# A change to a kernel

A Trainium2 kernel in raw Bass. Each change is traced through the code before it is run; then its result is given, and at the end why.

## The inputs

The reference program's inputs, by name, type and shape:

~~~text
x: float32 [4, 512, 512]
ctx_512: float32 [4, 512, 128]
mask_SxS2_bk1: bool [512, 512]
mask_BxS2_bf0: bool [4, 512]
g_xattn: float32 [1]
g_ffn: float32 [1]
L0_xattn_Wq: float32 [128, 128]
L0_xattn_bq: float32 [128]
L0_xattn_Wk: float32 [128, 128]
L0_xattn_bk: float32 [128]
L0_ffn_w_gate: float32 [512, 8]
L0_ffn_wi_0: float32 [8, 512, 256]
L0_ffn_wi_1: float32 [8, 512, 256]
L0_ffn_wo: float32 [8, 256, 512]
~~~

## The kernel

This version passes the check below. Parts that the changes do not touch are left out, as marked.

~~~python
from contextlib import ExitStack
import concourse.bass as bass
from concourse import mybir
F32 = mybir.dt.float32
BF16 = mybir.dt.bfloat16
I32 = mybir.dt.int32
U8 = mybir.dt.uint8
ALU = mybir.AluOpType
ACT = mybir.ActivationFunctionType
AX_X = mybir.AxisListType.X
P = 128
MASKED = -1e30
ALL_MASKED = -5e29
FAR_TILE = 512
RSQRT_MAGIC = 0x5F3759DF
EPS = 1e-5
TOP_K = 2
ROW_BUFS = 4
def dims(x, ctx, w_gate, wi_0):
    B, S, D = x.shape
    E, M = w_gate.shape[1], wi_0.shape[2]
    tokens = B * S
    return dict(
        B=B, S=S, D=D, H=ctx.shape[2], E=E, M=M, tokens=tokens, KT=S // P, NT=tokens // P,
        DC=D // P, MC=M // P, ROW=D + E,
        TILES=(TOP_K * tokens + E * (P - 1)) // P,
    )
def gated_attention_moe(nc, x, ctx_in, mask_st, mask_bt, g_attn, g_ffn, wq, bq, wk, bk,
                        w_gate, wi_0, wi_1, wo, out, rows):
    n = dims(x, ctx_in, w_gate, wi_0)
    B, S, D, H, E, M = (n[k] for k in ("B", "S", "D", "H", "E", "M"))
    tokens, KT, NT, DC, MC, ROW, TILES = (n[k] for k in ("tokens", "KT", "NT", "DC", "MC", "ROW", "TILES"))
    scale = float(H) ** -0.5
    PAIRS = TOP_K * NT
    LOOPS = (TILES - 3) // ROW_BUFS
    assert H == P and D == 512 and M == 256 and 1 + LOOPS * ROW_BUFS + 2 == TILES
    with ExitStack() as ctx:
        def sb(name, shape, dt=F32):
            return ctx.enter_context(nc.sbuf_tensor(name, shape, dt))
        def sem(name):
            return ctx.enter_context(nc.semaphore(name))
        bank = [ctx.enter_context(nc.psum_tensor(f"bank{i}", [P, 512], F32)) for i in range(8)]
        ident = sb("ident", [P, P])
        ident_h = sb("ident_h", [P, P], BF16)
# ... lines 45 to 54 left out
        pad_row = sb("pad_row", [P, 1])
        zero_rows = sb("zero_rows", [P, ROW])
        wqk = sb("wqk", [P, 2, P])
        wqkT = sb("wqkT", [P, 2, P])
        bqk = sb("bqk", [P, 2])
        gates = sb("gates", [P, 2])
        tgates = sb("tgates", [P, 2])
        wg_sb = sb("wg_sb", [P, DC, E])
        wi_sb = sb("wi_sb", [P, E, DC, 2 * M])
        wo_sb = sb("wo_sb", [P, E, MC, D])
        m8 = sb("m8", [P, KT, S], U8)
        kp8 = sb("kp8", [B, S], U8)
        mask_s = sb("mask_s", [P, KT, S], BF16)
        mask_b = sb("mask_b", [B, S], BF16)
        x_sb = sb("x_sb", [P, B, KT, S])
        c_sb = sb("c_sb", [P, B, KT, P])
        cT = sb("cT", [P, S])
        qkT = sb("qkT", [P, 2, 2, S])
        prob = sb("prob", [P, 2, KT, S])
        xn = sb("xn", [P, 2, KT, D])
        xnT = sb("xnT", [P, 2, DC, P])
        stats = sb("stats", [P, 8, 6])
        mv = sb("mv", [P, 2, NT, 2])
        veps = sb("veps", [P, 2, NT])
        guess = sb("guess", [P, 2, NT])
        tmp = sb("tmp", [P, 2, NT])
        rstd = sb("rstd", [P, 2, NT])
        shift = sb("shift", [P, NT])
        smax = sb("smax", [P, NT])
        esc = sb("esc", [P, NT])
        ebi = sb("ebi", [P, NT])
        esum = sb("esum", [P, NT])
        live = sb("live", [P, NT])
        coef = sb("coef", [P, NT])
        logit = sb("logit", [P, NT, E])
        cand = sb("cand", [P, NT, E])
        eq = sb("eq", [P, NT, E])
        best = sb("best", [P, 2, NT])
        which = sb("which", [P, NT])
        gap = sb("gap", [P, NT])
        tgap = sb("tgap", [P, NT])
        share = sb("share", [P, 2, NT])
        wparts = sb("wparts", [P, 2, NT, E])
        wtok = sb("wtok", [P, NT, E])
        chose = sb("chose", [P, TOP_K, NT, E])
        chosen = sb("chosen", [P, E, NT], BF16)
        total = sb("total", [P, E, NT])
        incl = sb("incl", [P, E * NT])
# ... lines 103 to 112 left out
        hi_i = sb("hi_i", [P, PAIRS], I32)
        hi = sb("hi", [P, PAIRS])
        lo = sb("lo", [P, PAIRS])
        offset = sb("offset", [P, PAIRS])
        row_f = sb("row_f", [P, TILES])
        slot_row = sb("slot_row", [P, TILES], I32)
        cmp_t = old_c[:, PAIRS * E:PAIRS * E + TILES * E].rearrange("p (t e) -> p t e", e=E)
        eid = sb("eid", [P, TILES])
        eid_i = sb("eid_i", [P, TILES], I32)
        is_exp = old_c[:, (PAIRS + TILES) * E:(PAIRS + 2 * TILES) * E].rearrange("p (t e) -> p t e", e=E)
        gidx = sb("gidx", [P, ROW_BUFS], I32)
        sidx = sb("sidx", [P, 2], I32)
        xg = xn[:, :, :, :].rearrange("p a k d -> p (a k d)")[:, 0:ROW_BUFS * ROW]\
            .rearrange("p (q n) -> p q n", q=ROW_BUFS)
        old_prob = prob[:, :, :, :].rearrange("p a k d -> p (a k d)")
        def reuse(start, width):
            return old_prob[:, start:start + 2 * width].rearrange("p (a n) -> p a n", a=2)
        at_lane = old_prob[:, 0:PAIRS * P // 2].bitcast(BF16).rearrange("p (c l) -> p c l", l=P)
        old_x = x_sb[:, 0].rearrange("p k d -> p (k d)")
        at_tile = old_x[:, 0:PAIRS * TILES // 2].bitcast(BF16).rearrange("p (c t) -> p c t", t=TILES)
        tile_val = x_sb[:, 1].rearrange("p k d -> p (k d)")[:, 0:PAIRS * TILES].bitcast(BF16)\
            .rearrange("p (c a t) -> p c a t", a=2, t=TILES)
        xgT = reuse(0, D)
        y_sb = reuse(2 * D, D)
# ... lines 137 to 143 left out
        ps_xT = bank[6]
        ps_logit = bank[7]
        ps_within, ps_total, ps_slot = bank[0], bank[1], bank[4]
        ps_h, ps_gT, ps_iT, ps_y = bank[0:2], bank[2:4], bank[4:6], bank[6:8]
# ... lines 148 to 154 left out
        s_const = sem("constants_made")
# ... lines 156 to 171 left out
        s_dve = sem("dve_step")
        s_aff = sem("exp_operands_ready")
        s_e = sem("exp_done")
        s_x1 = sem("x1_done")
        s_gs = sem("rsqrt_guessed")
        s_sh = sem("norm_operands_ready")
        s_shv = sem("last_norm_operands_ready")
        s_xn = sem("xn_done")
        s_xT = sem("xn_transposed")
        s_xTc = sem("xnT_copied")
        s_lg = sem("logits_made")
        s_best = sem("top2_found")
        s_gap = sem("gap_ready")
        s_tgap = sem("gap_squashed")
        s_wt = sem("token_weights_ready")
        s_x1st = [sem(f"x1_stored_{b}") for b in range(B)]
        s_xnst = [sem(f"xn_stored_{i}") for i in range(2)]
        s_wst = sem("token_weights_stored")
        s_zst = sem("padding_stored")
        s_ch = sem("chosen_ready")
        s_rank = sem("ranks_made")
        s_lo = sem("slots_ready")
        s_at = sem("pair_tiles_placed")
        s_off = sem("pair_offsets_placed")
        s_oh = sem("lane_onehots_ready")
# ... lines 197 to 212 left out
        s_si = sem("scatter_index_ready")
        s_pass = sem("waits_passed")
        block = ctx.enter_context(nc.Block())
        out_v = out[0:tokens, :].rearrange("(b k p) d -> b p k d", b=B, p=P)
        xn_v = rows[0:tokens, 0:D].rearrange("(b k p) d -> b p k d", b=B, p=P)
        wt_v = rows[0:tokens, D:ROW].rearrange("(i p) e -> p i e", p=P)
        NORM_GROUPS = [(KT * b, KT * (b + 1)) for b in range(B - 1)] + [(NT - KT, NT - 2)]
        def await_x1(eng, b, k):
            eng.wait_ge(s_x1, KT * b + k + 1)
        def tiles(t, b):
            return t[:, b * KT:(b + 1) * KT]
        @block.sync
        def _(sp):
            half = KT // 2
            x0 = x[0].rearrange("(k p) d -> p k d", p=P)
            for b in range(B):
                sp.dma_start(c_sb[:, b], ctx_in[b].rearrange("(k p) h -> p k h", p=P)).then_inc(s_c[b], 16)
                if b == 0:
                    for i in range(2):
                        sp.dma_start(x_sb[:, 0, i * half:(i + 1) * half], x0[:, i * half:(i + 1) * half, :])\
                          .then_inc(s_x[i], 16)
                    sp.dma_start(m8[:, :, :], mask_st.rearrange("(k p) t -> p k t", p=P)).then_inc(s_m8, 16)
                else:
                    sp.dma_start(x_sb[:, b], x[b].rearrange("(k p) d -> p k d", p=P)).then_inc(s_x[b + 1], 16)
            for e in range(E):
                sp.dma_start(wi_sb[:, e, :, 0:M], wi_0[e].rearrange("(c p) m -> p c m", p=P)).then_inc(s_big, 16)
                sp.dma_start(wi_sb[:, e, :, M:2 * M], wi_1[e].rearrange("(c p) m -> p c m", p=P)).then_inc(s_big, 16)
                sp.dma_start(wo_sb[:, e, :, :], wo[e].rearrange("(c p) d -> p c d", p=P)).then_inc(s_big, 16)
            for b in range(B):
                await_x1(sp, b, KT - 1)
                sp.dma_start(out_v[b], x_sb[:, b]).then_inc(s_x1st[b], 16)
                sp.wait_ge(s_xn, KT * (b + 1))
                sp.dma_start(xn_v[b], xn[:, b % 2]).then_inc(s_xnst[b % 2], 16)
        @block.gpsimd
        def _(pool):
            step = [0]
            def link(ins):
                step[0] += 1
                ins.then_inc(s_pool, 1)
                pool.wait_ge(s_pool, step[0])
            def eye(t, pattern, fill=1.0, compare=ALU.not_equal):
                return pool.affine_select(out=t, in_=t, compare_op=compare, fill=fill, base=0, pattern=pattern,
                                          channel_multiplier=-1)
            pool.memset(batch_sel[:, :, :], 0.0)
            pool.memset(ident_h[:, :], 0.0)
            link(pool.memset(ident[:, :], 0.0))
            eye(ident[:, :], [[1, P]]).then_inc(s_const, 1)
            eye(ident_h[:, :], [[1, P]])
            eye(batch_sel[:, :, :], [[1, B], [0, P]]).then_inc(s_const, 1)
            pool.dma_start(kp8[:, :], mask_bt).then_inc(s_kp, 16)
            pool.dma_start(gates[:, 0:1], g_attn.partition_broadcast(P)).then_inc(s_gl, 16)
            pool.dma_start(gates[:, 1:2], g_ffn.partition_broadcast(P)).then_inc(s_gl, 16)
            pool.iota(expert_m[:, :], [[1, E]], base=-E, channel_multiplier=0, allow_small_or_imprecise_dtypes=True)
            link(pool.memset(upper[:, :], 1.0))
            eye(upper[:, :], [[1, P]], fill=0.0, compare=ALU.is_gt)
# ... lines 268 to 278 left out
            for g, (a, z) in enumerate(NORM_GROUPS):
# ... lines 280 to 286 left out
                link(pool.tensor_tensor(t, mv[:, 1, a:z, 0], rstd[:, 1, a:z], ALU.mult))
                pool.tensor_scalar(shift[:, a:z], t, -1.0, None, ALU.mult).then_inc(s_sh, 1)
            full = [P, NT, E]
            pool.wait_ge(s_best, 1)
            pool.tensor_tensor(gap[:, :], best[:, 0, :], best[:, 1, :], ALU.subtract).then_inc(s_gap, 1)
            pool.wait_ge(s_tgap, 1)
            for c, sign in enumerate((0.5, -0.5)):
                link(pool.tensor_scalar(share[:, c, :], tgap[:, :], sign, 0.5, ALU.mult, ALU.add))
# ... lines 295 to 297 left out
            pool.tensor_tensor(wtok[:, :, :], wparts[:, 0], wparts[:, 1], ALU.add).then_inc(s_wt, 1)
            pt = [P, PAIRS, TILES]
            pool.wait_ge(s_lo, 1)
            pool.wait_ge(s_x1st[1], 16)
            pool.wait_ge(s_xn, 2 * KT)
            pool.tensor_tensor(tile_val[:, :, 0, :], at_tile[:, :, :],
                               pair_tile[:, :, :].rearrange("p c i -> p (c i)").unsqueeze(2).to_broadcast(pt),
                               ALU.mult).then_inc(s_at, 1)
            pool.wait_ge(s_slot, 1)
            pool.wait_ge(s_zst, 32)
            pool.wait_ge(s_wst, 16)
            for i in range(2):
                pool.wait_ge(s_xnst[i], 16 * (B // 2))
            for b in range(B):
                pool.wait_ge(s_x1st[b], 16)
            def waited():
                pool.sem_inc(s_pass, 1)
            def gather(kk, r):
                q = r % ROW_BUFS
                pool.tensor_copy(gidx[:, q:q + 1], slot_row[:, bass.ds(ROW_BUFS * kk + r, 1)]).then_inc(s_gi, 1)
                pool.wait_ge(s_gi, ROW_BUFS * kk + r + 1)
                waited()
                pool.indirect_dma_start(xg[:, q, :], None, rows,
                                        bass.IndirectOffsetOnAxis(ap=gidx[:, q:q + 1], axis=0)).then_inc(s_g[q], 16)
            def scatter(kk, r):
                q = r % 2
                pool.tensor_copy(sidx[:, q:q + 1], slot_row[:, bass.ds(ROW_BUFS * kk + r, 1)]).then_inc(s_si, 1)
                pool.wait_ge(s_si, ROW_BUFS * kk + r + 1)
                pool.wait_ge(s_yc, ROW_BUFS * kk + r + 1)
                waited()
                pool.indirect_dma_start(out, bass.IndirectOffsetOnAxis(ap=sidx[:, q:q + 1], axis=0), y_sb[:, q, :],
                                        None, compute_op=ALU.add).then_inc(s_sct, 16)
                pool.wait_ge(s_sct, 16 * (ROW_BUFS * kk + r + 1))
# ... lines 331 to 342 left out
        def _(act):
# ... lines 344 to 346 left out
            act.dma_start(bqk[:, 1:2], bk.rearrange("(o a) -> o a", a=1)).then_inc(s_w, 16)
            act.dma_start(wg_sb[:, :, :], w_gate.rearrange("(c p) e -> p c e", p=P)).then_inc(s_w, 16)
            def project_out(b):
                act.wait_ge(s_cT, b + 1)
                if b >= 1:
                    act.wait_ge(s_k, b)
                act.activation(cT[:, :], ps_cT[:, :], ACT.Copy).then_inc(s_cTc, 1)
                if b >= 2:
                    act.wait_ge(s_sc, KT * (b - 1))
                act.wait_ge(s_q, b + 1)
                act.activation(qkT[:, b % 2, 0, :], ps_q[:, :], ACT.Identity, bias=bqk[:, 0:1]).then_inc(s_qc, 1)
                act.wait_ge(s_k, b + 1)
                act.activation(qkT[:, b % 2, 1, :], ps_k[:, :], ACT.Identity, bias=bqk[:, 1:2]).then_inc(s_kc, 1)
            def exp(b, k):
                i = KT * b + k
                act.wait_ge(s_aff, i + 1)
                act.activation(prob[:, b % 2, k, :], prob[:, b % 2, k, :], ACT.Exp, scale=esc[:, i:i + 1],
                               bias=ebi[:, i:i + 1], accum_out=esum[:, i:i + 1]).then_inc(s_e, 1)
            def norm(i):
                b, k = i // KT, i % KT
                if i == NT - 2:
                    act.wait_ge(s_shv, 1)
                elif k == 0:
                    act.wait_ge(s_sh, b + 1)
                    if b >= 2:
                        act.wait_ge(s_xnst[b % 2], 16 * (b // 2))
                        act.wait_ge(s_xT, KT * (b - 1))
                act.activation(xn[:, b % 2, k, :], x_sb[:, b, k, :], ACT.Identity,
                               scale=rstd[:, 1, i:i + 1], bias=shift[:, i:i + 1]).then_inc(s_xn, 1)
            def turned(i):
                act.wait_ge(s_xT, i + 1)
                if i >= 2:
                    act.wait_ge(s_lg, i - 1)
                act.activation(xnT[:, i % 2].rearrange("p c t -> p (c t)"), ps_xT[:, :], ACT.Copy).then_inc(s_xTc, 1)
            act.wait_ge(s_wT, 1)
            act.activation(wqkT[:, :, :].rearrange("p a o -> p (a o)"), ps_xT[:, 0:2 * P], ACT.Copy).then_inc(s_wTc, 1)
            act.wait_ge(s_w, 16 * 5)
            project_out(0)
            act.wait_ge(s_kp, 16)
            act.activation(mask_b[:, :], kp8[:, :], ACT.Copy, scale=MASKED).then_inc(s_mb, 1)
            act.wait_ge(s_m8, 16)
            for k in range(KT):
                act.activation(mask_s[:, k, :], m8[:, k, :], ACT.Copy, scale=MASKED).then_inc(s_ms, 1)
            act.wait_ge(s_gl, 32)
            act.activation(tgates[:, :], gates[:, :], ACT.Tanh).then_inc(s_tg, 1)
            for b in range(B + 2):
                if b + 1 < B:
                    project_out(b + 1)
                for k in range(KT):
                    if b < B:
                        exp(b, k)
                    i = KT * (b - 2) + k
                    if i >= 0:
                        norm(i)
                    if i >= 1:
                        turned(i - 1)
            turned(NT - 1)
            act.wait_ge(s_gap, 1)
            act.activation(tgap[:, :], gap[:, :], ACT.Tanh, scale=0.5).then_inc(s_tgap, 1)
            act.wait_ge(s_wt, 1)
            act.dma_start(wt_v, wtok[:, :, :]).then_inc(s_wst, 16)
            def rows_out(kk, r):
                j = ROW_BUFS * kk + r
                act.wait_ge(s_gT, j + 1)
                if r >= 2:
                    act.wait_ge(s_h, j - 1)
                act.activation(xgT[:, r % 2, :], ps_gT[r % 2][:, :], ACT.Copy).then_inc(s_gTc, 1)
            def silu(kk, r):
                j = ROW_BUFS * kk + r
                act.wait_ge(s_h, j + 1)
                if r >= 2:
                    act.wait_ge(s_in, j - 1)
                act.activation(gate[:, r % 2, :], ps_h[r % 2][:, 0:M], ACT.Silu).then_inc(s_gate, 1)
# ... lines 420 to 430 left out
        def _(pe):
            pe.wait_ge(s_w, 16 * 5)
            pe.wait_ge(s_const, 1)
            for i in range(2):
                last = pe.transpose(ps_xT[:, i * P:(i + 1) * P], wqk[:, i, :], ident[:, :])
            last.then_inc(s_wT, 1)
            def project(b):
                pe.wait_ge(s_c[b], 16)
                if b >= 1:
                    pe.wait_ge(s_kc, b)
                for k in range(KT):
                    last = pe.transpose(ps_cT[:, k * P:(k + 1) * P], c_sb[:, b, k, :], ident[:, :])
                last.then_inc(s_cT, 1)
                pe.wait_ge(s_cTc, b + 1)
                if b == 0:
                    pe.wait_ge(s_wTc, 1)
                if b >= 1:
                    pe.wait_ge(s_qc, b)
                pe.matmul(ps_q[:, :], wqkT[:, 0, :], cT[:, :], start=True, stop=True).then_inc(s_q, 1)
                pe.matmul(ps_k[:, :], wqkT[:, 1, :], cT[:, :], start=True, stop=True).then_inc(s_k, 1)
            def score(i):
                b, k = i // KT, i % KT
                if k == 0:
                    pe.wait_ge(s_qc, b + 1)
                    pe.wait_ge(s_kc, b + 1)
                if i >= 2:
                    pe.wait_ge(s_t1, i - 1)
                pe.matmul(ps_score[i % 2][:, :], qkT[:, b % 2, 0, k * P:(k + 1) * P], qkT[:, b % 2, 1, :],
                          start=True, stop=True)
                if i == 0:
                    pe.wait_ge(s_const, 2)
                    pe.wait_ge(s_mb, 1)
                if i < KT:
                    pe.wait_ge(s_ms, i + 1)
                if i >= 2:
                    pe.wait_ge(s_t2, i - 1)
                pe.matmul(ps_mask[i % 2][:, :], ident_h[:, :], mask_s[:, k, :], start=True, stop=False)
                pe.matmul(ps_mask[i % 2][:, :], batch_sel[:, b, :], mask_b[:, :], start=False, stop=True)\
                  .then_inc(s_sc, 1)
            def turn(i):
                b, k = i // KT, i % KT
                pe.wait_ge(s_xn, i + 1)
                if i >= 1:
                    pe.wait_ge(s_xTc, i)
                else:
                    pe.wait_ge(s_wTc, 1)
                for c in range(DC):
                    last = pe.transpose(ps_xT[:, c * P:(c + 1) * P], xn[:, b % 2, k, c * P:(c + 1) * P], ident[:, :])
                last.then_inc(s_xT, 1)
            def route(i):
                pe.wait_ge(s_xTc, i + 1)
                for c in range(DC):
                    last = pe.matmul(ps_logit[:, i * E:(i + 1) * E], xnT[:, i % 2, c, :], wg_sb[:, c, :],
                                     start=(c == 0), stop=(c == DC - 1))
                last.then_inc(s_lg, 1)
            project(0)
            score(0)
            score(1)
            for b in range(B + 2):
                if b + 1 < B:
                    project(b + 1)
                for k in range(KT):
                    i = KT * b + k
                    if i + 2 < NT:
                        score(i + 2)
                    if b >= 2:
                        turn(i - 2 * KT)
                    if i > 2 * KT:
                        route(i - 2 * KT - 1)
            route(NT - 1)
            pe.wait_ge(s_bconst, 1)
            pe.wait_ge(s_ch, 1)
            ch = chosen[:, :, :].rearrange("p e i -> p (e i)")
            pe.matmul(ps_total[:, 0:E * NT], ones[:, :], ch, start=True, stop=True)
            pe.matmul(ps_within[:, 0:E * NT], upper[:, :], ch, start=True, stop=True).then_inc(s_rank, 1)
            pe.wait_ge(s_at, 1)
            pe.wait_ge(s_off, 1)
            for j in range(PAIRS):
                if j % 8 == 0:
                    pe.wait_ge(s_oh, j // 8 + 1)
                last = pe.matmul(ps_slot[:, 0:2 * TILES], at_lane[:, j, :],
                                 tile_val[:, j].rearrange("p a t -> p (a t)"),
                                 start=(j == 0), stop=(j == PAIRS - 1))
            last.then_inc(s_sl, 1)
            def rows_turn(kk, r):
                j = ROW_BUFS * kk + r
                pe.wait_ge(s_g[r % ROW_BUFS], 16 * (kk + r // ROW_BUFS + 1))
                if r >= 2:
                    pe.wait_ge(s_gTc, j - 1)
                for c in range(DC):
                    last = pe.transpose(ps_gT[r % 2][:, c * P:(c + 1) * P],
                                        xg[:, r % ROW_BUFS, c * P:(c + 1) * P], ident[:, :])
                last.then_inc(s_gT, 1)
            def expert(kk, r):
                return pe.value_load(eid_i[0:1, bass.ds(ROW_BUFS * kk + r, 1)], min_val=0, max_val=E - 1)
            def hidden(kk, r, e):
                j = ROW_BUFS * kk + r
                pe.wait_ge(s_gTc, j + 1)
                if r >= 2:
                    pe.wait_ge(s_in, j - 1)
                for c in range(DC):
                    last = pe.matmul(ps_h[r % 2][:, :], xgT[:, r % 2, c * P:(c + 1) * P],
                                     wi_sb[:, bass.ds(e, 1), c, :], start=(c == 0), stop=(c == DC - 1))
                last.then_inc(s_h, 1)
            def inter_turn(kk, r):
                j = ROW_BUFS * kk + r
                pe.wait_ge(s_in, j + 1)
                if r >= 2:
                    pe.wait_ge(s_iTc, j - 1)
                for c in range(MC):
                    last = pe.transpose(ps_iT[r % 2][:, c * P:(c + 1) * P], inter[:, r % 2, c * P:(c + 1) * P],
                                        ident[:, :])
                last.then_inc(s_iT, 1)
            def down(kk, r, e):
                j = ROW_BUFS * kk + r
                pe.wait_ge(s_iTc, j + 1)
                if r >= 2:
                    pe.wait_ge(s_yc, j - 1)
                for c in range(MC):
                    last = pe.matmul(ps_y[r % 2][:, :], interT[:, r % 2, c * P:(c + 1) * P],
                                     wo_sb[:, bass.ds(e, 1), c, :], start=(c == 0), stop=(c == MC - 1))
                last.then_inc(s_y, 1)
            pe.wait_ge(s_big, 16 * 3 * E)
            pe.wait_ge(s_eid, 1)
            rows_turn(0, 0)
            hidden(0, 0, expert(0, 0))
            rows_turn(0, 1)
            inter_turn(0, 0)
            def step_tile(kk, r, last=False):
                hidden(kk, r, expert(kk, r))
                if not last:
                    rows_turn(kk, r + 1)
                down(kk, r - 1, expert(kk, r - 1))
                inter_turn(kk, r)
            step_tile(0, 1)
            with pe.Fori(0, LOOPS) as kk:
                for r in range(2, 2 + ROW_BUFS):
                    step_tile(kk, r)
            step_tile(0, TILES - 1, last=True)
            down(0, TILES - 1, expert(0, TILES - 1))
        @block.vector
        def _(dve):
            steps = [0]
            def link(ins):
                steps[0] += 1
                ins.then_inc(s_dve, 1)
                dve.wait_ge(s_dve, steps[0])
            def bcast(ap, shape):
                return ap.to_broadcast(shape)
            def statistics(norm, i):
                link(dve.bn_stats(stats[:, i % 8, :], x_sb[:, i // KT, i % KT, :]))
                return dve.bn_aggr(mv[:, norm, i, :], stats[:, i % 8, :])
            def guessed(norm, a, z):
                v, y = veps[:, norm, a:z], guess[:, norm, a:z]
                link(dve.tensor_scalar(v, mv[:, norm, a:z, 1], EPS, None, ALU.add))
                link(dve.tensor_scalar(y.bitcast(I32), v.bitcast(I32), 1, None, ALU.arith_shift_right))
                return dve.tensor_scalar(y.bitcast(I32), y.bitcast(I32), -1.0, float(RSQRT_MAGIC), ALU.mult, ALU.add)
            def newton(norm, a, z):
                v, y, t = veps[:, norm, a:z], guess[:, norm, a:z], tmp[:, norm, a:z]
                for n in range(3):
                    link(dve.tensor_tensor(t, y, y, ALU.mult))
                    link(dve.scalar_tensor_tensor(out=t, in0=t, scalar=-0.5, in1=v, op0=ALU.mult, op1=ALU.mult))
                    link(dve.scalar_tensor_tensor(out=rstd[:, norm, a:z] if n == 2 else y, in0=t, scalar=1.5, in1=y,
                                                  op0=ALU.add, op1=ALU.mult))
            def first_rstd(a, z):
                link(guessed(0, a, z))
                newton(0, a, z)
                link(dve.tensor_scalar(esc[:, a:z], rstd[:, 0, a:z], scale, None, ALU.mult))
            def first_stats(i):
                b, k = i // KT, i % KT
                if b > 0 and k == 0:
                    dve.wait_ge(s_x[b + 1], 16)
                elif b == 0 and k % (KT // 2) == 0:
                    dve.wait_ge(s_x[k // (KT // 2)], 16)
                return statistics(0, i)
            def attend(b, k):
                i = KT * b + k
                dve.wait_ge(s_sc, i + 1)
                s = prob[:, b % 2, k, :]
                if b >= 2 and k == 0:
                    await_x1(dve, b - 2, KT - 1)
                dve.scalar_tensor_tensor(out=s, in0=x_sb[:, b, k, :], scalar=mv[:, 0, i, 0:1],
                                         in1=ps_score[i % 2][:, :], op0=ALU.subtract,
                                         op1=ALU.mult).then_inc(s_t1, 1)
                dve.wait_ge(s_t1, i + 1)
                dve.tensor_tensor_reduce(s, s, ps_mask[i % 2][:, :], 1.0, -3e38, ALU.add, ALU.max,
                                         smax[:, i:i + 1]).then_inc(s_t2, 1)
                dve.wait_ge(s_t2, i + 1)
                dve.scalar_tensor_tensor(out=ebi[:, i:i + 1], in0=smax[:, i:i + 1], scalar=-1.0,
                                         in1=esc[:, i:i + 1], op0=ALU.mult, op1=ALU.mult).then_inc(s_aff, 1)
            def coefficients(b):
                lv, cf = tiles(live, b), tiles(coef, b)
                link(dve.tensor_scalar(lv, tiles(smax, b), ALL_MASKED, None, ALU.is_gt))
                dve.wait_ge(s_e, KT * (b + 1))
                link(dve.tensor_tensor(cf, tiles(esum, b), lv, ALU.mult))
                link(dve.reciprocal(cf, cf))
                if b == 0:
                    dve.wait_ge(s_tg, 1)
                link(dve.scalar_tensor_tensor(out=cf, in0=cf, scalar=tgates[:, 0:1], in1=lv, op0=ALU.mult,
                                              op1=ALU.mult))
            def residual(b, k):
                i = KT * b + k
                dve.scalar_tensor_tensor(out=x_sb[:, b, k, :], in0=prob[:, b % 2, k, :], scalar=coef[:, i:i + 1],
                                         in1=x_sb[:, b, k, :], op0=ALU.mult, op1=ALU.add).then_inc(s_x1, 1)
                await_x1(dve, b, k)
                return statistics(1, i)
            for i in range(2 * KT):
                last = first_stats(i)
            link(last)
            first_rstd(0, 2 * KT)
            for k in range(KT):
                attend(0, k)
                for i in (2 * KT + 2 * k, 2 * KT + 2 * k + 1):
                    last = first_stats(i)
            link(last)
            first_rstd(2 * KT, NT)
            for b in range(1, B):
# ... lines 648 to 661 left out
            link(guessed(1, NT - 2, NT))
            newton(1, NT - 2, NT)
            dve.scalar_tensor_tensor(out=shift[:, NT - 2:NT], in0=mv[:, 1, NT - 2:NT, 0], scalar=-1.0,
                                     in1=rstd[:, 1, NT - 2:NT], op0=ALU.mult, op1=ALU.mult).then_inc(s_shv, 1)
            dve.wait_ge(s_bconst, 1)
            dve.wait_ge(s_lg, NT)
            link(dve.tensor_copy(logit[:, :, :].rearrange("p i e -> p (i e)"), ps_logit[:, 0:NT * E]))
            full = [P, NT, E]
            em = bcast(expert_m[:, :].unsqueeze(1), full)
            for c in range(TOP_K):
                one = chose[:, c]
                link(dve.tensor_reduce(best[:, c, :], logit[:, :, :], AX_X, ALU.max))
                link(dve.tensor_tensor(eq[:, :, :], logit[:, :, :], bcast(best[:, c, :].unsqueeze(2), full),
                                       ALU.is_equal))
                link(dve.tensor_tensor(cand[:, :, :], eq[:, :, :], em, ALU.mult))
                link(dve.tensor_reduce(which[:, :], cand[:, :, :], AX_X, ALU.min))
                ins = dve.tensor_tensor(one, em, bcast(which[:, :].unsqueeze(2), full), ALU.is_equal)
                if c == 0:
                    link(ins)
# ... lines 681 to 715 left out
            dve.wait_ge(s_x1st[0], 16)
            dve.wait_ge(s_xn, KT)
            dve.tensor_tensor(at_tile[:, :, :], bcast(tile_far[:, :].unsqueeze(1), pt),
                              bcast(hi[:, :].unsqueeze(2), pt), ALU.is_equal).then_inc(s_lo, 1)
            link(dve.tensor_scalar(offset[:, :], lo[:, :], -1.0, lane[:, 0:1], ALU.mult, ALU.add))
            dve.wait_ge(s_x1st[1], 16)
            dve.wait_ge(s_xn, 2 * KT)
            dve.wait_ge(s_lo, 1)
            dve.tensor_tensor(tile_val[:, :, 1, :], at_tile[:, :, :], bcast(offset[:, :].unsqueeze(2), pt),
                              ALU.mult).then_inc(s_off, 1)
            for a in range(0, PAIRS, 8):
                dve.tensor_tensor(at_lane[:, a:a + 8, :], bcast(lane_row[:, :].unsqueeze(1), pl),
                                  bcast(lo[:, a:a + 8].unsqueeze(2), pl), ALU.is_equal).then_inc(s_oh, 1)
            te = [P, TILES, E]
            link(dve.tensor_tensor(cmp_t[:, :, :], bcast(tile_row[:, :].unsqueeze(2), te),
                                   bcast(tend[:, :].unsqueeze(1), te), ALU.is_ge))
            link(dve.tensor_reduce(eid[:, :], cmp_t[:, :, :], AX_X, ALU.add))
            link(dve.tensor_scalar(eid[:, :], eid[:, :], float(E - 1), None, ALU.min))
# ... lines 734 to 741 left out
            def slot_weight(kk, r):
                j = ROW_BUFS * kk + r
                q = r % ROW_BUFS
                dve.wait_ge(s_g[q], 16 * (kk + r // ROW_BUFS + 1))
                dve.scalar_tensor_tensor(out=wdump[:, r % 2, :], in0=xg[:, q, D:ROW], scalar=1.0,
                                         in1=is_exp[:, bass.ds(j, 1), :].rearrange("p a e -> p (a e)"),
                                         op0=ALU.mult, op1=ALU.mult,
                                         accum_out=wslot[:, r % 2:r % 2 + 1]).then_inc(s_ws, 1)
            def combine(kk, r):
                j = ROW_BUFS * kk + r
                dve.wait_ge(s_ws, j + 1)
                dve.wait_ge(s_gate, j + 1)
                if r >= 2:
                    dve.wait_ge(s_iT, j - 1)
                dve.scalar_tensor_tensor(out=inter[:, r % 2, :], in0=gate[:, r % 2, :], scalar=wslot[:, r % 2:r % 2 + 1],
                                         in1=ps_h[r % 2][:, M:2 * M], op0=ALU.mult, op1=ALU.mult).then_inc(s_in, 1)
            def inter_out(kk, r):
                j = ROW_BUFS * kk + r
                dve.wait_ge(s_iT, j + 1)
                if r >= 2:
                    dve.wait_ge(s_y, j - 1)
                dve.tensor_copy(interT[:, r % 2, :], ps_iT[r % 2][:, 0:M]).then_inc(s_iTc, 1)
            def y_out(kk, r):
                j = ROW_BUFS * kk + r
                dve.wait_ge(s_y, j + 1)
                if r >= 2:
                    dve.wait_ge(s_sct, 16 * (j - 1))
                dve.tensor_copy(y_sb[:, r % 2, :], ps_y[r % 2][:, :]).then_inc(s_yc, 1)
            slot_weight(0, 0)
            combine(0, 0)
            inter_out(0, 0)
            def step_tile(kk, r):
                slot_weight(kk, r)
                combine(kk, r)
                y_out(kk, r - 1)
                inter_out(kk, r)
# ... lines 778 to 783 left out
_INS = ['x', 'ctx_512', 'mask_SxS2_bk1', 'mask_BxS2_bf0', 'g_xattn', 'g_ffn', 'L0_xattn_Wq', 'L0_xattn_bq',
        'L0_xattn_Wk', 'L0_xattn_bk', 'L0_ffn_w_gate', 'L0_ffn_wi_0', 'L0_ffn_wi_1', 'L0_ffn_wo']
def kernel(**inputs):
# ... lines 787 to 792 left out
    for name in _INS:
        a = _np.ascontiguousarray(inputs[name])
        arrays[f"in_{name}_dram"] = a
        args.append(nc.dram_tensor(f"in_{name}_dram", a.shape, _mybir.dt.from_np(a.dtype), kind="ExternalInput").ap())
    B, S, D = inputs['x'].shape
    E = inputs['L0_ffn_w_gate'].shape[1]
    out = nc.dram_tensor("out_0_dram", (B * S + P, D), F32, kind="ExternalOutput").ap()
    rows = nc.dram_tensor("normed_rows", (B * S + P, D + E), F32, kind="Internal").ap()
# ... lines 801 to 804 left out
~~~

## The check

Each version is built for the chip and then run in the instruction-level simulator with its race detector on. The run must end, and the outputs must be finite and agree with the reference within bounds. A version can fail by a data race, a semaphore race, a deadlock, NaN or inf, wrong values, a read of memory that it has not written, or a refusal by the build. The simulator fills memory that was never written with NaN and refuses most reads of bytes that still belong to an earlier tile.

## Change 1, to the kernel above

~~~diff
--- before.py
+++ after.py
@@ -16,6 +16,7 @@
 EPS = 1e-5
 TOP_K = 2
 ROW_BUFS = 4
+SOFT_BUFS = 3
 def dims(x, ctx, w_gate, wi_0):
     B, S, D = x.shape
     E, M = w_gate.shape[1], wi_0.shape[2]
@@ -60,6 +61,8 @@
         gates = sb("gates", [P, 2])
         tgates = sb("tgates", [P, 2])
         wg_sb = sb("wg_sb", [P, DC, E])
+        wgc = sb("wgc", [P, DC, E])
+        mean_of = sb("mean_of", [P, P])
         wi_sb = sb("wi_sb", [P, E, DC, 2 * M])
         wo_sb = sb("wo_sb", [P, E, MC, D])
         m8 = sb("m8", [P, KT, S], U8)
@@ -70,9 +73,8 @@
         c_sb = sb("c_sb", [P, B, KT, P])
         cT = sb("cT", [P, S])
         qkT = sb("qkT", [P, 2, 2, S])
-        prob = sb("prob", [P, 2, KT, S])
-        xn = sb("xn", [P, 2, KT, D])
-        xnT = sb("xnT", [P, 2, DC, P])
+        prob = sb("prob", [P, SOFT_BUFS, KT, S])
+        x1T = sb("x1T", [P, 2, DC, P])
         stats = sb("stats", [P, 8, 6])
         mv = sb("mv", [P, 2, NT, 2])
         veps = sb("veps", [P, 2, NT])
@@ -93,6 +95,7 @@
         which = sb("which", [P, NT])
         gap = sb("gap", [P, NT])
         tgap = sb("tgap", [P, NT])
+        table_trial = sb("table_trial", [P, 1])
         share = sb("share", [P, 2, NT])
         wparts = sb("wparts", [P, 2, NT, E])
         wtok = sb("wtok", [P, NT, E])
@@ -122,12 +125,12 @@
         is_exp = old_c[:, (PAIRS + TILES) * E:(PAIRS + 2 * TILES) * E].rearrange("p (t e) -> p t e", e=E)
         gidx = sb("gidx", [P, ROW_BUFS], I32)
         sidx = sb("sidx", [P, 2], I32)
-        xg = xn[:, :, :, :].rearrange("p a k d -> p (a k d)")[:, 0:ROW_BUFS * ROW]\
-            .rearrange("p (q n) -> p q n", q=ROW_BUFS)
         old_prob = prob[:, :, :, :].rearrange("p a k d -> p (a k d)")
+        xg_end = ROW_BUFS * ROW
+        xg = old_prob[:, 0:xg_end].rearrange("p (q n) -> p q n", q=ROW_BUFS)
         def reuse(start, width):
-            return old_prob[:, start:start + 2 * width].rearrange("p (a n) -> p a n", a=2)
-        at_lane = old_prob[:, 0:PAIRS * P // 2].bitcast(BF16).rearrange("p (c l) -> p c l", l=P)
+            return old_prob[:, xg_end + start:xg_end + start + 2 * width].rearrange("p (a n) -> p a n", a=2)
+        at_lane = old_prob[:, KT * S:KT * S + PAIRS * P // 2].bitcast(BF16).rearrange("p (c l) -> p c l", l=P)
         old_x = x_sb[:, 0].rearrange("p k d -> p (k d)")
         at_tile = old_x[:, 0:PAIRS * TILES // 2].bitcast(BF16).rearrange("p (c t) -> p c t", t=TILES)
         tile_val = x_sb[:, 1].rearrange("p k d -> p (k d)")[:, 0:PAIRS * TILES].bitcast(BF16)\
@@ -175,17 +178,19 @@
         s_x1 = sem("x1_done")
         s_gs = sem("rsqrt_guessed")
         s_sh = sem("norm_operands_ready")
+        s_cm = sem("router_means_made")
+        s_wgc = sem("router_weights_centred")
         s_shv = sem("last_norm_operands_ready")
         s_xn = sem("xn_done")
-        s_xT = sem("xn_transposed")
-        s_xTc = sem("xnT_copied")
+        s_xT = sem("x1_transposed")
+        s_xTc = sem("x1T_copied")
         s_lg = sem("logits_made")
         s_best = sem("top2_found")
         s_gap = sem("gap_ready")
         s_tgap = sem("gap_squashed")
         s_wt = sem("token_weights_ready")
         s_x1st = [sem(f"x1_stored_{b}") for b in range(B)]
-        s_xnst = [sem(f"xn_stored_{i}") for i in range(2)]
+        s_xnst = [sem(f"xn_stored_{b}") for b in range(B)]
         s_wst = sem("token_weights_stored")
         s_zst = sem("padding_stored")
         s_ch = sem("chosen_ready")
@@ -216,6 +221,7 @@
         out_v = out[0:tokens, :].rearrange("(b k p) d -> b p k d", b=B, p=P)
         xn_v = rows[0:tokens, 0:D].rearrange("(b k p) d -> b p k d", b=B, p=P)
         wt_v = rows[0:tokens, D:ROW].rearrange("(i p) e -> p i e", p=P)
+        LAG = KT + 2
         NORM_GROUPS = [(KT * b, KT * (b + 1)) for b in range(B - 1)] + [(NT - KT, NT - 2)]
         def await_x1(eng, b, k):
             eng.wait_ge(s_x1, KT * b + k + 1)
@@ -242,7 +248,7 @@
                 await_x1(sp, b, KT - 1)
                 sp.dma_start(out_v[b], x_sb[:, b]).then_inc(s_x1st[b], 16)
                 sp.wait_ge(s_xn, KT * (b + 1))
-                sp.dma_start(xn_v[b], xn[:, b % 2]).then_inc(s_xnst[b % 2], 16)
+                sp.dma_start(xn_v[b], prob[:, b % SOFT_BUFS]).then_inc(s_xnst[b], 16)
         @block.gpsimd
         def _(pool):
             step = [0]
@@ -257,6 +263,7 @@
             pool.memset(ident_h[:, :], 0.0)
             link(pool.memset(ident[:, :], 0.0))
             eye(ident[:, :], [[1, P]]).then_inc(s_const, 1)
+            pool.memset(mean_of[:, :], 1.0 / D)
             eye(ident_h[:, :], [[1, P]])
             eye(batch_sel[:, :, :], [[1, B], [0, P]]).then_inc(s_const, 1)
             pool.dma_start(kp8[:, :], mask_bt).then_inc(s_kp, 16)
@@ -306,9 +313,8 @@
             pool.wait_ge(s_slot, 1)
             pool.wait_ge(s_zst, 32)
             pool.wait_ge(s_wst, 16)
-            for i in range(2):
-                pool.wait_ge(s_xnst[i], 16 * (B // 2))
             for b in range(B):
+                pool.wait_ge(s_xnst[b], 16)
                 pool.wait_ge(s_x1st[b], 16)
             def waited():
                 pool.sem_inc(s_pass, 1)
@@ -360,7 +366,7 @@
             def exp(b, k):
                 i = KT * b + k
                 act.wait_ge(s_aff, i + 1)
-                act.activation(prob[:, b % 2, k, :], prob[:, b % 2, k, :], ACT.Exp, scale=esc[:, i:i + 1],
+                act.activation(prob[:, b % SOFT_BUFS, k, :], prob[:, b % SOFT_BUFS, k, :], ACT.Exp, scale=esc[:, i:i + 1],
                                bias=ebi[:, i:i + 1], accum_out=esum[:, i:i + 1]).then_inc(s_e, 1)
             def norm(i):
                 b, k = i // KT, i % KT
@@ -368,16 +374,13 @@
                     act.wait_ge(s_shv, 1)
                 elif k == 0:
                     act.wait_ge(s_sh, b + 1)
-                    if b >= 2:
-                        act.wait_ge(s_xnst[b % 2], 16 * (b // 2))
-                        act.wait_ge(s_xT, KT * (b - 1))
-                act.activation(xn[:, b % 2, k, :], x_sb[:, b, k, :], ACT.Identity,
+                act.activation(prob[:, b % SOFT_BUFS, k, :], x_sb[:, b, k, :], ACT.Identity,
                                scale=rstd[:, 1, i:i + 1], bias=shift[:, i:i + 1]).then_inc(s_xn, 1)
             def turned(i):
                 act.wait_ge(s_xT, i + 1)
                 if i >= 2:
                     act.wait_ge(s_lg, i - 1)
-                act.activation(xnT[:, i % 2].rearrange("p c t -> p (c t)"), ps_xT[:, :], ACT.Copy).then_inc(s_xTc, 1)
+                act.activation(x1T[:, i % 2].rearrange("p c t -> p (c t)"), ps_xT[:, :], ACT.Copy).then_inc(s_xTc, 1)
             act.wait_ge(s_wT, 1)
             act.activation(wqkT[:, :, :].rearrange("p a o -> p (a o)"), ps_xT[:, 0:2 * P], ACT.Copy).then_inc(s_wTc, 1)
             act.wait_ge(s_w, 16 * 5)
@@ -389,20 +392,28 @@
                 act.activation(mask_s[:, k, :], m8[:, k, :], ACT.Copy, scale=MASKED).then_inc(s_ms, 1)
             act.wait_ge(s_gl, 32)
             act.activation(tgates[:, :], gates[:, :], ACT.Tanh).then_inc(s_tg, 1)
-            for b in range(B + 2):
+            for b in range(B):
                 if b + 1 < B:
                     project_out(b + 1)
                 for k in range(KT):
-                    if b < B:
-                        exp(b, k)
-                    i = KT * (b - 2) + k
-                    if i >= 0:
-                        norm(i)
-                    if i >= 1:
-                        turned(i - 1)
-            turned(NT - 1)
+                    i = KT * b + k
+                    exp(b, k)
+                    if i >= LAG:
+                        turned(i - LAG)
+                    if b >= 2 and 1 <= k <= KT // 2:
+                        for q in range(2):
+                            norm(KT * (b - 2) + 2 * (k - 1) + q)
+            for i in range(KT):
+                norm(NT - 2 * KT + i)
+                turned(NT - LAG + i)
+            for i in range(NT - LAG + KT, NT):
+                turned(i)
+            for i in range(NT - KT, NT):
+                norm(i)
             act.wait_ge(s_gap, 1)
             act.activation(tgap[:, :], gap[:, :], ACT.Tanh, scale=0.5).then_inc(s_tgap, 1)
+            act.wait_ge(s_tgap, 1)
+            act.activation(table_trial[:, :], tgap[:, 0:1], ACT.Silu)
             act.wait_ge(s_wt, 1)
             act.dma_start(wt_v, wtok[:, :, :]).then_inc(s_wst, 16)
             def rows_out(kk, r):
@@ -434,6 +445,10 @@
             for i in range(2):
                 last = pe.transpose(ps_xT[:, i * P:(i + 1) * P], wqk[:, i, :], ident[:, :])
             last.then_inc(s_wT, 1)
+            pe.wait_ge(s_const, 2)
+            for c in range(DC):
+                last = pe.matmul(ps_logit[:, 0:E], mean_of[:, :], wg_sb[:, c, :], start=(c == 0), stop=(c == DC - 1))
+            last.then_inc(s_cm, 1)
             def project(b):
                 pe.wait_ge(s_c[b], 16)
                 if b >= 1:
@@ -469,34 +484,39 @@
                   .then_inc(s_sc, 1)
             def turn(i):
                 b, k = i // KT, i % KT
-                pe.wait_ge(s_xn, i + 1)
+                await_x1(pe, b, k)
                 if i >= 1:
                     pe.wait_ge(s_xTc, i)
                 else:
                     pe.wait_ge(s_wTc, 1)
                 for c in range(DC):
-                    last = pe.transpose(ps_xT[:, c * P:(c + 1) * P], xn[:, b % 2, k, c * P:(c + 1) * P], ident[:, :])
+                    last = pe.transpose(ps_xT[:, c * P:(c + 1) * P], x_sb[:, b, k, c * P:(c + 1) * P], ident[:, :])
                 last.then_inc(s_xT, 1)
             def route(i):
                 pe.wait_ge(s_xTc, i + 1)
+                if i == 0:
+                    pe.wait_ge(s_wgc, 1)
                 for c in range(DC):
-                    last = pe.matmul(ps_logit[:, i * E:(i + 1) * E], xnT[:, i % 2, c, :], wg_sb[:, c, :],
+                    last = pe.matmul(ps_logit[:, i * E:(i + 1) * E], x1T[:, i % 2, c, :], wgc[:, c, :],
                                      start=(c == 0), stop=(c == DC - 1))
                 last.then_inc(s_lg, 1)
             project(0)
             score(0)
             score(1)
-            for b in range(B + 2):
+            for b in range(B):
                 if b + 1 < B:
                     project(b + 1)
                 for k in range(KT):
                     i = KT * b + k
                     if i + 2 < NT:
                         score(i + 2)
-                    if b >= 2:
-                        turn(i - 2 * KT)
-                    if i > 2 * KT:
-                        route(i - 2 * KT - 1)
+                    if i >= LAG:
+                        turn(i - LAG)
+                    if i > LAG:
+                        route(i - LAG - 1)
+            for i in range(NT - LAG, NT):
+                turn(i)
+                route(i - 1)
             route(NT - 1)
             pe.wait_ge(s_bconst, 1)
             pe.wait_ge(s_ch, 1)
@@ -550,19 +570,25 @@
                     last = pe.matmul(ps_y[r % 2][:, :], interT[:, r % 2, c * P:(c + 1) * P],
                                      wo_sb[:, bass.ds(e, 1), c, :], start=(c == 0), stop=(c == MC - 1))
                 last.then_inc(s_y, 1)
+            for i in range(9):
+                pe.matmul(ps_gT[0][:, :], ident_h[:, :], at_lane[:, 0:4, :].rearrange("p c l -> p (c l)"),
+                          start=True, stop=True)
             pe.wait_ge(s_big, 16 * 3 * E)
             pe.wait_ge(s_eid, 1)
             rows_turn(0, 0)
+            rows_turn(0, 1)
             hidden(0, 0, expert(0, 0))
-            rows_turn(0, 1)
+            hidden(0, 1, expert(0, 1))
             inter_turn(0, 0)
+            rows_turn(0, 2)
+            down(0, 0, expert(0, 0))
+            inter_turn(0, 1)
             def step_tile(kk, r, last=False):
                 hidden(kk, r, expert(kk, r))
                 if not last:
                     rows_turn(kk, r + 1)
                 down(kk, r - 1, expert(kk, r - 1))
                 inter_turn(kk, r)
-            step_tile(0, 1)
             with pe.Fori(0, LOOPS) as kk:
                 for r in range(2, 2 + ROW_BUFS):
                     step_tile(kk, r)
@@ -606,9 +632,9 @@
             def attend(b, k):
                 i = KT * b + k
                 dve.wait_ge(s_sc, i + 1)
-                s = prob[:, b % 2, k, :]
-                if b >= 2 and k == 0:
-                    await_x1(dve, b - 2, KT - 1)
+                s = prob[:, b % SOFT_BUFS, k, :]
+                if b >= SOFT_BUFS and k == 0:
+                    dve.wait_ge(s_xnst[b - SOFT_BUFS], 16)
                 dve.scalar_tensor_tensor(out=s, in0=x_sb[:, b, k, :], scalar=mv[:, 0, i, 0:1],
                                          in1=ps_score[i % 2][:, :], op0=ALU.subtract,
                                          op1=ALU.mult).then_inc(s_t1, 1)
@@ -630,7 +656,7 @@
                                               op1=ALU.mult))
             def residual(b, k):
                 i = KT * b + k
-                dve.scalar_tensor_tensor(out=x_sb[:, b, k, :], in0=prob[:, b % 2, k, :], scalar=coef[:, i:i + 1],
+                dve.scalar_tensor_tensor(out=x_sb[:, b, k, :], in0=prob[:, b % SOFT_BUFS, k, :], scalar=coef[:, i:i + 1],
                                          in1=x_sb[:, b, k, :], op0=ALU.mult, op1=ALU.add).then_inc(s_x1, 1)
                 await_x1(dve, b, k)
                 return statistics(1, i)
@@ -638,6 +664,9 @@
                 last = first_stats(i)
             link(last)
             first_rstd(0, 2 * KT)
+            dve.wait_ge(s_cm, 1)
+            dve.tensor_tensor(wgc[:, :, :], wg_sb[:, :, :], bcast(ps_logit[:, 0:E].unsqueeze(1), [P, DC, E]),
+                              ALU.subtract).then_inc(s_wgc, 1)
             for k in range(KT):
                 attend(0, k)
                 for i in (2 * KT + 2 * k, 2 * KT + 2 * k + 1):
@@ -665,8 +694,11 @@
                                      in1=rstd[:, 1, NT - 2:NT], op0=ALU.mult, op1=ALU.mult).then_inc(s_shv, 1)
             dve.wait_ge(s_bconst, 1)
             dve.wait_ge(s_lg, NT)
-            link(dve.tensor_copy(logit[:, :, :].rearrange("p i e -> p (i e)"), ps_logit[:, 0:NT * E]))
+            dve.wait_ge(s_sh, len(NORM_GROUPS))
+            dve.wait_ge(s_shv, 1)
             full = [P, NT, E]
+            link(dve.tensor_tensor(logit[:, :, :], ps_logit[:, 0:NT * E].rearrange("p (i e) -> p i e", e=E),
+                                   bcast(rstd[:, 1, :].unsqueeze(2), full), ALU.mult))
             em = bcast(expert_m[:, :].unsqueeze(1), full)
             for c in range(TOP_K):
                 one = chose[:, c]
~~~

### Trace

1. The diff, hunk by hunk.
- `SOFT_BUFS = 3`; new SBUF `wgc`, `mean_of`, `table_trial`.
- `prob` grows from 2 to 3 slots; `xn` goes; `xnT` becomes `x1T`.
- `xg` moves to `old_prob[:, 0:xg_end]`, `reuse` shifts by `xg_end`, `at_lane` starts at `KT * S`.
- Semaphores `s_cm`, `s_wgc`; `s_xnst` becomes one per batch; `LAG = KT + 2`.
- sync: the xn store reads `prob[:, b % SOFT_BUFS]`.
- gpsimd: memset of `mean_of`; waits on all `s_xnst[b]`.
- scalar: `norm` writes `prob`; two waits removed; order rewritten; Silu trial.
- tensor: router mean matmul into `ps_logit` (bank 7); `turn` reads `x_sb`; `route` uses `wgc`; loop rewritten; nine matmuls into `ps_gT[0]` (bank 2); expert prologue reordered.
- vector: `attend` waits on `s_xnst[b - SOFT_BUFS]`; `wgc` made; logits scaled by `rstd`.

2. Sizes. `tile_val` takes PAIRS*TILES floats of one `x_sb` batch (2048). With D = S = 512, KT = 4; B = 4 and E = 8 give tokens 2048, NT = 16, PAIRS = 32, TILES = (4096 + 1016)//128 = 39, and 1 + 9*4 + 2 = 39 satisfies the assertion. PAIRS*TILES = 1248 fits; B = 8 would need 64*71 = 4544 and would not. B = 4 and E = 8 are therefore taken. ROW = 520, so `xg_end` = 2080. `prob` holds 6144 floats: slot 0 is [0,2048), slot 1 [2048,4096), slot 2 [4096,6144). `at_lane` takes 32*64 = 2048 floats, exactly slot 1. `xgT` is [2080,3104) and `y_sb` [3104,4128). SBUF growth is 2048 floats for `prob`, less 4096 for `xn`, plus small tensors, so space shrinks.

3. Router means. The chain is `mean_of` memset, then the later Pool instruction `eye(batch_sel...)...then_inc(s_const, 1)`, then `pe.wait_ge(s_const, 2)`. The memset has no increment of its own, and Pool cores may start a next instruction before others finish; but each core finishes its own share of the memset before its share of `batch_sel`, and the increment needs all eight cores, so the count covers it. `wg_sb` is covered by `s_w` 80. Four fp32 matmuls with 1/D sum to column means on every partition. DVE reads one PSUM input after `s_cm`; route(0) waits `s_wgc` before it reuses bank 7 columns 0:8. That place is ordered.

4. Is the algebra right? Normalised x times W equals rstd*(x - mean)W, and (x - mean)W = x(W - column mean of W). `logit` multiplies by `rstd[:, 1, :]` for all 16 tiles. Those of tiles 14 and 15 come from DVE's `newton`; those of tiles 0..13 are made before Pool's `s_sh` increments and are covered by the printed guard on `s_sh` at `len(NORM_GROUPS)` = 4. The values agree.

5. Slot reuse within attention. Batch 0 uses slot 0: exp, residual, then `norm(0..3)` on ACT at b = 2, k = 1 and 2. `act.wait_ge(s_sh, 1)` follows statistics of batch 0, hence its residual reads. Batch 3 returns to slot 0; `attend(3, 0)` waits `s_xnst[0]` at 16, so the store has read the slot. The store for b waits `s_xn` at 4, 8, 12, 16. Those norms are issued in index order: 0..3 at b = 2, 4..7 at b = 3, 8..11 in the tail, then 12..15. This part closes at the `attend` wait.

6. Could the new order deadlock? PE at i = 6 issues score(8), then turn(0), which needs `s_x1` 1. Scores 0..8 precede it, so DVE can attend through tile 6 before needing PE again. The residual interleaving is left out (partly left out: kernel). ACT's `turned(0)` follows exp(1,2), and `norm(0)` at b = 2, k = 1 follows exp(2,1). Within attention, sync's stores are waited on only for batch 0 at `attend(3, 0)`, and norms 0..3 need nothing that comes behind that wait. No cycle is visible.

7. `at_lane` and the moved xn. Slot 1 last holds batch 1's normalised rows, read by `sp.dma_start(xn_v[b], prob[:, b % SOFT_BUFS]).then_inc(s_xnst[b], 16)` with b = 1. DVE later writes the same bytes: `dve.tensor_tensor(at_lane[:, a:a + 8, :], ...)` for a = 0, 8, 16, 24. Which wait orders the DMA read before these writes? Just before stand `s_x1st[0]` 16, `s_xn` 4, `s_x1st[1]` 16, `s_xn` 8 and `s_lo` 1. `s_xn` 8 says ACT wrote the rows; it lets the store start and says nothing of its end. `s_x1st[1]` counts the `out_v[1]` store, issued before the xn store. The Trainium skill's DMA page says completion comes only with a DMA's own full count, and that DMAs through one engine are not ordered.

8. Is there an indirect path? The printed waits on `s_xnst` are DVE's in `attend`, index 0 only (b = 3), and Pool's loop `pool.wait_ge(s_xnst[b], 16)`. Pool's loop comes after `pool.wait_ge(s_slot, 1)`, and slots come from PE matmuls that read `at_lane`, so it is downstream. ACT and PE never wait on `s_xnst`; ACT's only such wait was in `norm` and the diff removes it. `s_lg` 16 descends from x_sb and `s_x1`. DVE lines 681 to 715 are left out; an old wait there would have used the two-entry counts, and the old `at_lane` lay in a `prob` that no DMA read, so nothing printed shows an order. The write is unordered with the DMA read.

9. The old code had `xn` separate, so writing `at_lane` into `prob` needed only DVE's own residual reads and ACT's exps. Sharing the slot adds the DMA as a reader; the guard is absent.

10. The nine added matmuls read `at_lane[:, 0:4, :]`, floats [2048,2304), after the last placing matmul's `s_sl` increment. Gather slot q = 3 writes `xg` [1560,2080), which includes [2048,2080). Pool starts gathers after `s_slot`, which follows `s_sl`, not these matmuls; no increment follows them until rows_turn's `s_gT`. The gather prologue is left out, but if gather 3 needs no `s_gT`, that is a second unordered pair. Bank 2 itself is rewritten by PE with a new start and is harmless.

11. Expert prologue: turn 0, turn 1, hidden 0, hidden 1, inter_turn 0, turn 2, down 0, inter_turn 1. hidden(1) needs `s_gTc` 2, and rows_out(1) needs only `s_gT` 2. turn(2) needs `s_gTc` 1. Counts still rise in index order. The Silu trial reads `tgap` after `s_tgap` and writes a private column.

12. Weighing. The arithmetic and semaphore counts hold. The first fault met is DVE's `at_lane` write over slot 1 against the batch 1 xn store, with no printed path through `s_xnst[1]`; the gather against the added matmuls comes later. In time the store probably ends well before, so values may be right, but the race detector asks for an order. The forecast is a data race.

Verdict before the run: it fails with a data race (chance of passing: 8 in 100).

### Result

The version failed with a data race.

~~~text
RaceCondition: Single-core race (core 0)
WRITE(prob) without proper synchronization with prior op READ(prob) that updates xn_stored_1 to 16, but this WRITE only waited on xn_stored_1 >= 0. The prior op is SDMA packets on HWDGE queue of SP (qSPDynamicHW) engines 0,1,2,3,4,5,6,7,8,9,10,11,12,13,14,15 (#37 on engine 0).
Prior Instruction I-93 :  SP DMACopy wait:S[xn_done]>=8 out=[dt.float32@normed_rows_set+266240:[[520, 128], [66560, 4], [1, 512]]] in=[dt.float32@prob_set+2048:[[6144, 128], [512, 4], [1, 512]]] queue=qSPDynamicHW mode=Copy oob_is_err=True cce_op=AluOpType.bypass single_packet=False ant_dge_precooked=True  update:S[xn_stored_1]+=16
Current Instruction I-2094 : DVE TensorTensor out=[dt.bfloat16@prob_set+4096:[[12288, 128], [1, 1024]]] in=[dt.float32@lane_row_set:[[128, 128], [0, 8], [1, 128]], dt.float32@lo_set:[[32, 128], [1, 8], [0, 128]]] op=AluOpType.is_equal  update:S[lane_onehots_ready]++1
~~~

## Trying a fix

Step 7 found this fault: the prior READ is batch 1's store from `prob_set+2048`, counted by `xn_stored_1`; the DVE WRITE at bf16 offset 4096 is the same slot. A wait for 16 before the `at_lane` loop closes it. Step 10's likely overlap goes by reading pairs 4 to 7.

~~~diff
--- before.py
+++ after.py
@@ -572,5 +572,5 @@
                 last.then_inc(s_y, 1)
             for i in range(9):
-                pe.matmul(ps_gT[0][:, :], ident_h[:, :], at_lane[:, 0:4, :].rearrange("p c l -> p (c l)"),
+                pe.matmul(ps_gT[0][:, :], ident_h[:, :], at_lane[:, 4:8, :].rearrange("p c l -> p (c l)"),
                           start=True, stop=True)
             pe.wait_ge(s_big, 16 * 3 * E)
@@ -756,4 +756,5 @@
             dve.tensor_tensor(tile_val[:, :, 1, :], at_tile[:, :, :], bcast(offset[:, :].unsqueeze(2), pt),
                               ALU.mult).then_inc(s_off, 1)
+            dve.wait_ge(s_xnst[1], 16)
             for a in range(0, PAIRS, 8):
                 dve.tensor_tensor(at_lane[:, a:a + 8, :], bcast(lane_row[:, :].unsqueeze(1), pl),
~~~

`s_xnst[1]` receives one store's 16, so the wait covers its whole read before all four `at_lane` writes. That store needs only x1 and norms 4 to 7, which are upstream, so no cycle arises. The nine matmuls now read floats 2304 to 2559, beyond `xg_end` 2080; `xgT` there is written only after `s_gT`. The left-out buffers and prologues of Pool, ACT and DVE remain the risk, a modest one. Chance of passing: 84 in 100.

The patched version passed the check.

The run confirms that DVE's added wait orders the `at_lane` writes; it was not run on a chip. The patch cures the fault, giving up any overlap of that store with these writes; the wait could also stand beside DVE's `s_xn` wait for `2 * KT`. Moving the matmuls' read was not tested alone, so its need is unproven. The forecast's "only x1 and norms 4 to 7" is too narrow: `s_xn` 8 counts norms 0 to 7.

## Why change 1 failed

By the Trainium skill's DMA page, only the full count of 16 means that a transfer is complete, so the count that lets a store start orders no write after its read. The code supplies the rest. Before the change `xn` was a separate tensor, and the one printed DMA that read `prob`, the scatter from `y_sb`, came after `at_lane` was used.

On a chip. The same unordered pair exists there, so a late store would put one-hot bits into `rows`; that timing is not run.

The trace in hindsight. The decisive steps were 7 and 8: `s_xn` 8 "lets the store start and says nothing of its end", and no printed wait leads DVE to `s_xnst[1]`. The result settles the doubt about the left-out DVE lines: no wait there orders the pair. Step 6 miscounts: scores 0..8 let DVE attend through tile 8, not only tile 6; its finding of no cycle stands. Step 8 says that no DMA read the old `prob`, but the scatter read `y_sb`, a view of it; that read comes after `at_lane` is used, so the finding is unchanged.

B = 4 was inferred in step 2; the message's `lo_set` row of 32 is PAIRS, so NT = 16 and B = 4, and the store's shape, four tiles at row pitch 520, fits D + E = 520.

Step 10's second pair is unordered as far as the printed lines go, but the gather prologue is left out and no message reports it. The patched version no longer has that overlap, so its pass does not settle whether the pair was a race. Steps 6, 8 and 10 leaned on left-out lines and said so.

To carry over. When a change lets a buffer serve as the source of a store and a compute engine later writes those bytes, here through another view, find, on the writing engine, an order that proves that store complete, such as a wait for its own full completion count, or an order that descends from one; the semaphore that let the store start does not serve.
